# A change to a kernel

A Trainium2 kernel in raw Bass. Each change is traced through the code before it is run; then its result is given, and at the end why.

## The inputs

The reference program's inputs, by name, type and shape:

~~~text
L0_attn_x: float32 [2, 1024, 128]
L0_attn_Wq: float32 [4, 128, 128]
L0_attn_bq: float32 [4, 128]
L0_attn_Wk: float32 [4, 128, 128]
L0_attn_bk: float32 [4, 128]
L0_attn_Wv: float32 [4, 128, 128]
L0_attn_bv: float32 [4, 128]
L0_attn_Wo: float32 [4, 128, 128]
L0_attn_bo: float32 [4, 128]
L0_attn_u_bias: float32 [4, 16, 8]
L0_attn_W1: float32 [4, 512, 128]
L0_attn_b1: float32 [4, 512]
L0_attn_W2: float32 [4, 128, 512]
L0_attn_b2: float32 [4, 128]
L0_attn_ln1_w: float32 [4, 128]
L0_attn_ln1_b: float32 [4, 128]
L0_attn_ln2_w: float32 [4, 128]
L0_attn_ln2_b: float32 [4, 128]
L0_ffn_w_router: float32 [8, 128]
L0_ffn_W1: float32 [8, 512, 128]
L0_ffn_b1: float32 [8, 512]
L0_ffn_W2: float32 [8, 128, 512]
L0_ffn_b2: float32 [8, 128]
L0_ffn_Ws1: float32 [512, 128]
L0_ffn_bs1: float32 [512]
L0_ffn_Ws2: float32 [128, 512]
L0_ffn_bs2: float32 [128]
~~~

## The kernel

This version passes the check below. Parts that the changes do not touch are left out, as marked.

~~~python
import concourse.bass as bass
from concourse import mybir
from contextlib import ExitStack
import numpy as np
F32 = mybir.dt.float32
BF16 = mybir.dt.bfloat16
I32 = mybir.dt.int32
ALU = mybir.AluOpType
ACT = mybir.ActivationFunctionType
AX = mybir.AxisListType
B, S, D = 2, 1024, 128
L, NH, DH = 4, 16, 8
FF, E = 512, 8
P = 128
QT = S // P
BLK = 512
NB = S // BLK
TB = BLK // P
G = 4
NQ = NH // G
FT = FF // P
NT = B * QT
EXPERTS = E + 1
# ... lines 24 to 26 left out
EPS_OUT, EPS_LAYER = 1e-5, 1e-6
# ... lines 28 to 35 left out
UNITS = [(0, 0), (0, 3), (0, 1), (0, 2), (1, 0), (1, 5), (1, 1), (1, 7), (1, 2), (1, 6), (1, 3), (1, 4)]
CHUNKS = [(1, 0, 256), (3, 0, 512), (4, 0, 512), (5, 0, 512), (0, 0, 128), (2, 0, 384), (5, 512, 256),
          (6, 0, 512), (6, 512, 384), (7, 0, 512), (4, 512, 128), (7, 512, 512)]
NU = len(UNITS)
# ... lines 40 to 44 left out
RING = 4
V_COLS = DH + 1
A_USES, A_ACT, A_DVE = 10, 8, 2
A_POOL, A_SPLIT, A_SUB = 4, 6, 3
D_USES, D_ACT, D_DVE = 16, 12, 4
NEWTON = 3
LN_OPS = 2 * QT + 2 + 4 * NEWTON
VA, VD = 8, 8
# ... lines 53 to 57 left out
D_UP, D_GELU = (21, 25), 29
D_DOWN = ((31, 31, 31, 31), (32, 33, 34, 35))
A_STATS, A_AGGR, A_NEWTON, A_CENTRE = (36, 37), 38, 39, (42, 43)
A_BLOCK = (44, 49)
A_HIGH, A_MIDDLE = (2, 4, 4), (4, 6, 6)
# ... lines 63 to 68 stand in the diff
    return t >= TB * b
def span(u):
    b, t = UNITS[u]
    first = max(0, t - TB * b) * P
    return first, BLK - first
MASKED = [u for u in range(NU) if diagonal(u)]
def build(nc, x_d, wa_d, va_d, wd_d, vd_d, rows_d, wr_d, we_d, be_d, ident_d, identb_d, maskb_d, rot_d, kst_d,
          out_d):
    ctx = ExitStack()
    with ctx:
        def sb(name, shape, dt=F32):
            return ctx.enter_context(nc.sbuf_tensor(name, shape, dt))
        def sem(name):
            return ctx.enter_context(nc.semaphore(name))
        scratch = nc.dram_tensor("split_scratch", [B, 3, 3, D, S], BF16, kind="Internal").ap()
        q_stack = sb("q_stack", [P, NQ, G, S], BF16)
        k_stack = sb("k_stack", [P, NQ, G, S], BF16)
        probs = sb("probs", [P, RING, G, BLK])
# ... lines 87 to 99 left out
        vd = sb("vd", [P, VD])
# ... lines 101 to 107 left out
        stats = sb("stats", [P, NT, 6])
        moments = sb("moments", [P, NT, 2])
        var = sb("var", [P, NT])
        rstd = sb("rstd", [P, NT])
        newton = sb("newton", [P, NT])
        ident = sb("ident", [P, P])
        ident_b = sb("ident_b", [P, P], BF16)
        mask_b = sb("mask_b", [P, P], BF16)
        acc = sb("acc", [P, NT, D])
# ... lines 117 to 122 stand in the diff
        wr = sb("wr", [P, E])
        b2_rows = sb("b2_rows", [EXPERTS, D])
        logit = sb("logit", [P, NT, E])
        prob_e = sb("prob_e", [P, NT, E])
        rank = sb("rank", [P, NT, E])
        cmp = sb("cmp", [P, NT, E])
        one_col = sb("one_col", [P, NT])
        gates = sb("gates", [P, NT, EXPERTS])
        gates_e = sb("gates_e", [P, EXPERTS, NT])
        flat = work[:, :, :, :].rearrange("p a b c -> p (a b c)")
        x2_t = flat[:, 0:NT * P]
        gates_t = flat[0:EXPERTS, NT * P:2 * NT * P]
        def bank(name):
            return ctx.enter_context(nc.psum_tensor(name, [P, 512], F32))
        bank_max = [bank("bank_max0"), bank("bank_max1")]
        bank_score = [bank("bank_score0"), bank("bank_score1")]
        bank_pv = [bank("bank_pv0"), bank("bank_pv1")]
        bank_small = bank("bank_small")
        bank_proj = bank("bank_proj")
        const_in = sem("const_in")
        x_in = sem("x_in")
# ... lines 144 to 149 left out
        score_ready = sem("score_ready")
# ... lines 151 to 166 left out
        a_pool = [sem(f"a_pool{n}") for n in range(NB)]
        a_normed, d_normed = sem("a_normed"), sem("d_normed")
        d_ready, d_act, d_dve = sem("d_ready"), sem("d_act"), sem("d_dve")
        d_gelu = sem("d_gelu")
        bias_added = sem("bias_added")
        ln_a, ln_d, ln_x = sem("ln_a"), sem("ln_d"), sem("ln_x")
        x_normed = sem("x_normed")
        xt_ready, xt_read = sem("xt_ready"), sem("xt_read")
        router_done, router = sem("router_done"), sem("router")
        router_exp = sem("router_exp")
        gates_ready, gates_read = sem("gates_ready"), sem("gates_read")
        b2_ready, b2_read = sem("b2_ready"), sem("b2_read")
# ... lines 179 to 185 stand in the diff
        def n_exp(q, u, g):
            return (q * NU + u) * G + g + 1 + 2
        def n_mask(q, u):
            return q * len(MASKED) + MASKED.index(u) + 1
        def n_pv(q, u):
            return q * NU + u + 1 + RING
        def n_pv_read(q, b):
            return q * NB + b + 1 + NB
        def n_max(v, g):
            return v * G + g + 1
        def n_max_done(v, g):
# ... lines 197 to 202 stand in the diff
            for what, dst, row, runs in ((0, q_stack, 0, Q_RUNS), (1, q_stack, REL, Q_RUNS),
                                         (2, k_stack, 0, K_RUNS)):
                for first, count, step in runs:
                    parts = scratch[b, first:first + (count if step else 1), what, ch, :]\
                        .rearrange("i (d g) t -> i d (g t)", g=G)
                    n = count * DH
                    sp.dma_start(dst[row:row + n, s, :, :].rearrange("p g t -> p (g t)"),
                                 parts.broadcast_to((count, DH, G * S))).then_inc(stack_in[s], 16)
                    row += n
        N_STACK = 16 * 3 * len(Q_RUNS)
        def load_shift(sp, q, s, par):
            sp.wait_ge(neg_done, q * 2 + 2)
            for i in range(2):
                sp.dma_start(q_stack[SHIFT + i:SHIFT + i + 1, s, :, :].rearrange("o g (t c) -> o (g t) c", c=P),
                             neg_top[:, par, i, :]).then_inc(shift_in[s], 16)
        def store_split(sp, H):
# ... lines 219 to 221 left out
            for n in range(NB):
                for what, ready in ((0, 0), (1, 2), (2, 1)):
                    sp.wait_ge(a_pool[n], H[0] * A_POOL + 2 + ready + 1)
# ... lines 225 to 235 left out
        def load_d_weights(sp, l):
# ... lines 237 to 242 left out
            sp.dma_start(wo[:, :], w[:, 0:D]).then_inc(wd_in, 16)
            sp.dma_start(w1[:, :], w[:, D:D + FF]).then_inc(wd_in, 16)
            sp.dma_start(w2[:, :, :].rearrange("p a n -> p (a n)"), w[:, D + FF:D + 2 * FF]).then_inc(wd_in, 16)
            sp.dma_start(vd[:, :], v).then_inc(wd_in, 16)
            sp.dma_start(rows[:, :, :].rearrange("p a n -> p (a n)"), r.broadcast_to((P, 2 * D)))\
              .then_inc(wd_in, 16)
        N_WA, N_WD = 32, 80
        def sp_half(sp, H, b, layer, before=True, more=True):
            nxt = (H + 1, 1 - b)
            if more and b == 1:
                for done, count in ((a_act, A_ACT), (a_dve_n, A_DVE), (a_ready, A_USES)):
                    sp.wait_ge(done, (H + 1) * count)
# ... lines 255 to 261 stand in the diff
                load_stacks(sp, nxt, 0)
            load_shift(sp, H * NQ + 3, 3, 1)
            if more:
                sp.wait_ge(score_ready, n_score(H * NQ + 1, NU - 1, G - 1))
                load_stacks(sp, nxt, 1)
                sp.wait_ge(score_ready, n_score(H * NQ + 2, NU - 1, G - 1))
                load_stacks(sp, nxt, 2)
                load_shift(sp, H * NQ + 4, 0, 0)
                sp.wait_ge(score_ready, n_score(H * NQ + 3, NU - 1, G - 1))
                load_stacks(sp, nxt, 3)
            if before and b == 0:
                for done, count in ((d_dve, D_DVE), (d_gelu, NB), (bias_added, 2 * NB)):
                    sp.wait_ge(done, H * count)
                    sp.sem_inc(passed, 1)
                load_d_weights(sp, layer)
        def statistics(dve, chain, base, src, t0, n, eps, stages=(0, 1, 2, 3)):
            for half in range(2):
                if half in stages:
                    for t in range(half * n // 2, (half + 1) * n // 2):
                        nc.vector.bn_stats(stats[:, t, :], src[:, t0 + t, :]).then_inc(chain, 1)
            if 2 in stages:
                dve.wait_ge(chain, base + n)
                dve.sem_inc(passed, 1)
                for t in range(n):
                    nc.vector.bn_aggr(moments[:, t, :], stats[:, t, :]).then_inc(chain, 1)
            if 3 in stages:
                first_root(dve, chain, base, n, eps)
                newton_steps(dve, nc.vector, chain, base, n)
# ... lines 290 to 308 left out
        def centre(dst, src, t, ts):
            return nc.vector.tensor_scalar(dst[:, t, :], src[:, ts, :], moments[:, t, 0:1], rstd[:, t:t + 1],
                                           ALU.subtract, ALU.mult)
        def norm_steps(dve, p, H, b, chain, places, normed):
            stat, aggr, newt, cent = places
            stages = [i for i, at in enumerate((*stat, aggr)) if p == at]
# ... lines 315 to 318 left out
            for n in range(NB):
                if p == cent[n]:
                    if n == 0:
                        dve.wait_ge(chain, (H + 1) * LN_OPS)
                    for t in range(n * TB, (n + 1) * TB):
                        last = centre(centred, h, t, b * QT + t)
# ... lines 325 to 354 left out
        def a_pe(pe, p, H, b, layer, first=False):
            for n in range(NB):
# ... lines 357 to 375 left out
                else:
                    for t in range(TB):
                        tt = n * TB + t
                        last = nc.tensor.matmul(bank_proj[:, t * P:(t + 1) * P], xn_t[:, tt * P:(tt + 1) * P],
# ... lines 380 to 382 left out
        def a_act_steps(act, p, H, b, layer):
            for n in range(NB):
                j = p - A_BLOCK[n]
                pool = H * A_POOL + 1
                if 0 <= j < 5 and j != 2:
# ... lines 388 to 392 left out
                    if j == 0:
                        nc.scalar.activation(xn_t[:, n * BLK:(n + 1) * BLK], bank_proj[:, :], ACT.Identity,
                                             bias=va[:, 6:7], scale=va[:, 5:6]).then_inc(a_act, 1)
# ... lines 396 to 436 left out
        def d_pe(pe, p, H, b, layer, last_half=False):
            for n in range(NB):
                tok = slice(n * TB, (n + 1) * TB)
                if p == D_CONTEXT[n]:
# ... lines 441 to 449 left out
                    for t in range(TB):
                        last = nc.tensor.transpose(bank_proj[:, t * P:(t + 1) * P],
# ... lines 452 to 454 left out
                if p == D_WO[n]:
# ... lines 456 to 458 left out
                    for t in range(TB):
                        tt = n * TB + t
                        last = nc.tensor.matmul(bank_proj[:, t * P:(t + 1) * P], d_t[:, tt * P:(tt + 1) * P],
                                                wo[:, :], start=True, stop=True)
                    last.then_inc(d_ready, 1)
                if p == D_TURN[n]:
# ... lines 465 to 467 left out
                    else:
                        pe.wait_ge(d_dve, H * D_DVE + 2)
                    for t in range(TB):
                        last = nc.tensor.transpose(bank_proj[:, t * P:(t + 1) * P], centred[:, n * TB + t, :],
                                                   ident[:, :])
                    last.then_inc(d_ready, 1)
                f = p - D_UP[n]
                if 0 <= f < FT:
                    pe.wait_ge(d_act, H * D_ACT + 4 + FT * n + f)
                    nc.tensor.matmul(bank_proj[:, :], w1[:, f * P:(f + 1) * P], d_t[:, n * BLK:(n + 1) * BLK],
                                     start=True, stop=True).then_inc(d_ready, 1)
                for t in range(TB):
                    if p != D_DOWN[n][t]:
                        continue
                    if t == 0:
                        pe.wait_ge(d_gelu, H * NB + n + 1)
# ... lines 484 to 494 stand in the diff
                    if n == 0:
                        act.wait_ge(wd_in, (layer + 1) * N_WD)
                    act.wait_ge(d_ready, H * D_USES + n + 1)
                    nc.scalar.activation(d_t[:, blk], bank_proj[:, :], ACT.Identity, bias=vd[:, 0:1])\
                      .then_inc(d_act, 1)
                if p == D_TURN[n]:
                    act.wait_ge(d_ready, H * D_USES + 5 + n)
                    nc.scalar.activation(d_t[:, blk], bank_proj[:, :], ACT.Identity, bias=vd[:, 2:3],
                                         scale=vd[:, 1:2]).then_inc(d_act, 1)
# ... lines 504 to 514 stand in the diff
                nc.vector.tensor_tensor(dst, dst, bank_proj[:, :].rearrange("p (t c) -> p t c", t=TB), ALU.add)\
                  .then_inc(d_dve, 1)
            for n in range(NB):
                if p == D_WO[n]:
# ... lines 519 to 521 left out
                if p == D_STATS[n]:
                    dve.wait_ge(d_dve, H * D_DVE + n + 1)
                if p == D_DOWN[n][TB - 1]:
                    dve.wait_ge(bias_added, H * 2 * NB + NB + n + 1)
                    dve.wait_ge(d_ready, H * D_USES + 7 + FT * NB + n)
                    add_in(n)
                if p == A_STATS[n]:
                    dve.wait_ge(d_dve, H * D_DVE + NB + n + 1)
            norm_steps(dve, p, H, b, ln_d, (D_STATS, D_AGGR, D_NEWTON, D_CENTRE), d_normed)
        def d_pool_steps(pool, p, H, b, layer):
            if p == D_NEWTON:
                newton_steps(pool, nc.gpsimd, ln_d, H * LN_OPS, QT)
            for i, places in enumerate((D_ROW, D_ROW2)):
                for n in range(NB):
                    if p == places[n]:
                        if i == 0 and n == 0:
                            pool.wait_ge(wd_in, (layer + 1) * N_WD)
# ... lines 539 to 548 left out
        def pe_pass1(pe, H, v_rel):
            s, par, c = slot_of(v_rel)
# ... lines 551 to 565 left out
        def dve_pass1(dve, H, v_rel, midway=None):
            s, par, c = slot_of(v_rel)
# ... lines 568 to 626 left out
        def pe_pv(pe, q, b, s, u, halves=(0, 1)):
            blk, t = UNITS[u]
# ... lines 629 to 637 left out
            for i, (lo, hi) in enumerate(((0, cut), (cut, n))):
                if i not in halves or lo == hi:
                    continue
                for g in range(G):
                    last = nc.tensor.matmul(bank_pv[blk][32 * g:32 * g + V_COLS, first + lo:first + hi],
# ... lines 643 to 645 left out
                if i == 1:
                    last.then_inc(pv_done, 1)
        def act_pv_out(act, q, blk):
            act.wait_ge(pv_done, n_pv(q, LAST_OF[blk]))
            act.wait_ge(small_ready, n_small(q - 1, 2 * blk))
            nc.scalar.activation(context_raw[:, blk, :], bank_pv[blk][:, :], ACT.Copy).then_inc(pv_read, 1)
        def pe_tail(pe, q, blk, before):
            pe.wait_ge(pv_read, n_pv_read(q, blk))
            pe.wait_ge(small_read, before)
            for t in range(TB):
                last = nc.tensor.transpose(bank_small[:, t * P:(t + 1) * P], context_raw[:, blk, t * P:(t + 1) * P],
                                           ident[:, :])
            last.then_inc(small_ready, 1)
        def dve_tail(dve, q, s, blk, ready):
            dve.wait_ge(small_ready, ready)
            got = bank_small[:, :].rearrange("p (t g c) -> p t g c", t=TB, g=G)
            nc.vector.reciprocal(rden[:, :, :], got[:, :, :, DH]).then_inc(rden_done, 1)
            dve.wait_ge(rden_done, q * NB + blk + 1)
# ... lines 664 to 669 stand in the diff
        def pe_half(pe, H, b, layers, before=True, more=True):
            def place(p):
                if before:
# ... lines 673 to 678 stand in the diff
                    scores = pe_scores(pe, H, s, u)
                    v_rel = s * NU + u + AHEAD
                    maxes = pe_pass1(pe, H, v_rel) if v_exists(more, v_rel) else [None] * G
                    def pv(half):
                        if u >= LAG:
                            pe_pv(pe, q, b, s, u - LAG, half)
                        elif s > 0 or before:
                            pe_pv(pe, q - 1, b if s else 1 - b, (s - 1) % NQ, u - LAG + NU, half)
                    late = before and 2 * (s * NU + u) == D_GELU + 1
# ... lines 688 to 702 left out
                    if u == TOP and (more or s < NQ - 1):
# ... lines 704 to 706 left out
                    if not late:
                        place(2 * (s * NU + u) + 1)
        def act_half(act, H, b, layers, before=True, more=True):
            def place(p):
                if before:
# ... lines 712 to 717 stand in the diff
                    act_exps(act, H, s, u, lambda: place(2 * (s * NU + u)))
                    if u == RAW0:
                        act_pv_out(act, q, 0)
                    if u == RAW1 and (s > 0 or before):
                        act_pv_out(act, q - 1, 1)
                    place(2 * (s * NU + u) + 1)
        def dve_half(dve, H, b, layers, before=True, more=True):
            def place(p):
                if before:
# ... lines 727 to 732 stand in the diff
                    v_rel = s * NU + u + AHEAD
                    if v_exists(more, v_rel):
                        dve_pass1(dve, H, v_rel, lambda: place(2 * (s * NU + u)))
                    else:
                        place(2 * (s * NU + u))
                    if u == TAIL0:
                        dve_tail(dve, q, s, 0, n_small(q, 0))
                    if u == TOP and (more or s < NQ - 1):
# ... lines 741 to 745 left out
        def pool_half(pool, H, b, layers, before=True, more=True):
# ... lines 747 to 751 left out
            for s in range(NQ):
                for u in range(NU):
# ... lines 754 to 756 left out
                    place(2 * (s * NU + u) + 1)
        def run_halves(eng, half):
            half(eng, 0, 0, (0, 0, 0), before=False)
            with eng.Fori(0, L - 1) as l:
                half(eng, l * 2 + 1, 1, (l, l, l + 1))
                half(eng, l * 2 + 2, 0, (l, l + 1, l + 1))
# ... lines 763 to 780 stand in the diff
            for s in range(NQ):
                sp.sem_inc(stack_in[s], 16)
            sp.sem_inc(shift_in[NQ - 1], 16)
            for dst, src in ((ident[:, :], ident_d), (ident_b[:, :], identb_d), (mask_b[:, :], maskb_d),
                             (rot[:, :, :], rot_d), (wr[:, :], wr_d), (b2_rows[:, :], be_d[:, 0:D]),
                             (be[:, :, :], be_d[:, D:D + FF].rearrange("e (p f) -> p e f", p=P))):
                sp.dma_start(dst, src).then_inc(const_in, 16)
            for s in range(NQ):
                for g in range(G):
                    sp.dma_start(k_stack[REL:ROWS, s, g, :], kst_d).then_inc(const_in, 16)
            load_d_weights(sp, 0)
            store_split(sp, (0, 0))
            for s in range(NQ):
                load_stacks(sp, (0, 0), s)
            load_shift(sp, 0, 0, 0)
# ... lines 796 to 807 stand in the diff
                    sp.dma_start(we[:, par, :], we_d[bass.ds(i * 2 + par + 2, 1)].rearrange("o p n -> (o p) n"))\
                      .then_inc(we_in[par], 16)
            sp.wait_ge(down_ready, (E - 1) * (NB * B) + 2)
            sp.dma_start(we[:, 0, :], we_d[E]).then_inc(we_in[0], 16)
            sp.wait_ge(finished, 1)
            sp.dma_start(out_d.rearrange("b (t p) c -> p (b t) c", p=P), acc[:, :, :]).then_inc(out_done, 16)
            sp.wait_ge(out_done, 16)
        @block.gpsimd
        def _(pool):
            for n in range(NB):
                pool.sem_inc(a_pool[n], 1)
# ... lines 819 to 825 stand in the diff
            act.sem_inc(exp_done, 2)
            act.sem_inc(pv_read, 2)
            for p in range(PLACES):
# ... lines 829 to 865 stand in the diff
            pe.sem_inc(small_ready, 2)
            pe.wait_ge(const_in, N_CONST)
            pe.wait_ge(init_done, INIT)
            for p in range(PLACES):
                a_pe(pe, p, 0, 0, 0, first=True)
            for v in range(AHEAD):
                for item in pe_pass1(pe, 0, v):
                    pe_pass1_one(pe, item)
                if v == NU - 1:
                    pe_top(pe, 0, 0, None)
# ... lines 876 to 939 stand in the diff
        @block.vector
        def _(dve):
            nc.vector.memset(values[:, :, :, :, DH:V_COLS], 1.0).then_inc(init_done, 1)
            for b in bank_pv:
                nc.vector.memset(b[:, :], 0.0).then_inc(init_done, 1)
            nc.vector.memset(gates[:, :, E:E + 1], 1.0).then_inc(init_done, 1)
            nc.vector.memset(gates_e[:, E, :], 1.0).then_inc(init_done, 1)
            dve.sem_inc(max_done, 2)
            dve.sem_inc(small_read, 2)
            dve.wait_ge(x_in, 16)
            statistics(dve, ln_x, 0, h, 0, NT, EPS_OUT)
            n_x = LN_OPS + 2 * QT
            dve.wait_ge(ln_x, n_x)
            for t in range(NT):
                centre(h, h, t, t).then_inc(ln_x, 1)
            dve.wait_ge(ln_x, n_x + NT)
            dve.wait_ge(const_in, N_CONST)
            for p in range(PLACES):
                a_dve(dve, p, 0, 0, 0)
            for v in range(AHEAD):
                dve_pass1(dve, 0, v)
# ... lines 961 to 1029 stand in the diff
                    expert(e, par)
            take_gates(E, 0, slice(E, E + 1))
            expert(E, 0)
            dve.wait_ge(acc_done, EXPERTS * 4 + 2)
            nc.vector.scalar_tensor_tensor(acc[:, :, :], acc[:, :, :], MOE_SCALE, h[:, :, :], ALU.mult, ALU.add)\
# ... lines 1035 to 1040 left out
def constants():
# ... lines 1042 to 1054 left out
    ident = np.eye(P, dtype=np.float32)
    mask = np.where(np.arange(P)[None, :] > np.arange(P)[:, None], np.float32(NEG), np.float32(0))
    return ident, bf16_bits(ident), bf16_bits(mask), rot, bf16_bits(kst)
def kernel(**inp):
# ... lines 1059 to 1061 left out
    A = {k[8:]: v for k, v in a.items() if k.startswith("L0_attn_")}
# ... lines 1063 to 1069 left out
    tiles = lambda w: np.swapaxes(t(w).reshape(w.shape[0], FT, P, D), 1, 2).reshape(w.shape[0], P, FT * D)
    wd = np.concatenate([t(A["Wo"]), t(A["W1"]), tiles(A["W2"])], axis=2)
    vd = np.concatenate([np.stack([A["bv"], A["ln2_w"], A["ln2_b"]], axis=2),
# ... lines 1073 to 1076 left out
    we = np.concatenate([w1, w2], axis=2)
    b1 = np.concatenate([M["b1"], M["bs1"][None]], axis=0).reshape(EXPERTS, FT, P)
    b2 = np.concatenate([M["b2"], M["bs2"][None]], axis=0)
    be = np.concatenate([b2, np.swapaxes(b1, 1, 2).reshape(EXPERTS, FF)], axis=1)
# ... lines 1081 to 1094 left out
~~~

## The check

Each version is built for the chip and then run in the instruction-level simulator with its race detector on. The run must end, and the outputs must be finite and agree with the reference within bounds. A version can fail by a data race, a semaphore race, a deadlock, NaN or inf, wrong values, a read of memory that it has not written, or a refusal by the build. The simulator fills memory that was never written with NaN and refuses most reads of bytes that still belong to an earlier tile.

## Change 1, to the kernel above

~~~diff
--- before.py
+++ after.py
@@ -63,6 +63,13 @@
 A_SUBS = (3, 3, 5)
 A_ADDS = (5, 5, 7, 7)
 PLACES = A_BLOCK[1] + A_ADDS[-1] + 1
+F_ADD, F_STATS, F_AGGR, F_ROOT, F_CENTRE = 40, (42, 43), 44, 45, 46
+F_TURN, F_ROUTER, F_CHAIN = (50, 51), 52, 53
+ROUTER_STEPS = 5 + 3 * E + 3
+F_GATES = (F_CHAIN + ROUTER_STEPS, F_CHAIN + ROUTER_STEPS + 1)
+F_B2 = (F_GATES[1] + 1, F_GATES[1] + 2)
+F_PLACES = F_B2[1] + 1
+UP_AT, GELU_AT, DOWN_AT, ACC_AT = (0, 5, 12, 28), (0, 5, 12, 30), (7, 14, 30, 36), (9, 20, 32, 36)
 ORDER = np.arange(P).reshape(NQ, G, DH).transpose(0, 2, 1).reshape(P)
 def diagonal(u):
     b, t = UNITS[u]
@@ -117,6 +124,11 @@
         we = sb("we", [P, 2, 2 * FF])
         inner = [acc[:, :, :].rearrange("p a b -> p (a b)").rearrange("p (f n) -> p f n", f=FT),
                  we[:, :, :].rearrange("p a b -> p (a b)").rearrange("p (f n) -> p f n", f=FT)]
+        k_flat = k_stack[:, :, :, :].rearrange("p s g t -> p (s g t)").bitcast(F32)
+        inner_last = [k_flat[:, n * FT * BLK:(n + 1) * FT * BLK].rearrange("p (f n) -> p f n", f=FT)
+                      for n in range(NB)]
+        x_again = q_stack[:, 0, :, :].rearrange("p g t -> p (g t)").bitcast(F32)\
+            .rearrange("p (t c) -> p t c", c=D)
         be = sb("be", [P, EXPERTS, FT])
         b1_now = sb("b1_now", [P, 2, FT])
         gate_now = sb("gate_now", [P, 2, NT])
@@ -179,7 +191,7 @@
         we_in = [sem("we_in0"), sem("we_in1")]
         up_ready, gelu_done = sem("up_ready"), sem("gelu_done")
         down_ready, acc_done = sem("down_ready"), sem("acc_done")
-        gate_copied = sem("gate_copied")
+        gate_copied, gates_late = sem("gate_copied"), sem("gates_late")
         finished, out_done = sem("finished"), sem("out_done")
         def n_score(q, u, g):
             return (q * NU + u) * G + g + 1
@@ -197,6 +209,7 @@
             return v * G + g + 1 + 2
         def n_small(q, k):
             return q * 3 + k + 4
+        xv = x_d.rearrange("b (t p) c -> p (b t) c", p=P)
         def load_stacks(sp, H, s):
             b = H[1]
             ch = slice(s * G * DH, (s + 1) * G * DH)
@@ -255,7 +268,14 @@
                     sp.sem_inc(passed, 1)
                 load_a_weights(sp, layer + 1)
             load_shift(sp, H * NQ + 1, 1, 1)
+            if not more:
+                sp.wait_ge(score_ready, n_score(H * NQ, NU - 1, G - 1))
+                sp.dma_start(x_again, xv).then_inc(x_in, 16)
             load_shift(sp, H * NQ + 2, 2, 0)
+            if not more:
+                sp.wait_ge(d_dve, H * D_DVE)
+                for e in range(2):
+                    sp.dma_start(we[:, e, :], we_d[e]).then_inc(we_in[e], 16)
             if more:
                 store_split(sp, nxt)
                 sp.wait_ge(score_ready, n_score(H * NQ, NU - 1, G - 1))
@@ -484,11 +504,12 @@
                         if n:
                             pe.wait_ge(d_dve, H * D_DVE + 3)
                     for f in range(FT):
-                        last = nc.tensor.matmul(bank_proj[:, t * P:(t + 1) * P], inner[n][:, f, t * P:(t + 1) * P],
+                        last = nc.tensor.matmul(bank_proj[:, t * P:(t + 1) * P], (inner_last if last_half else inner)[n][:, f, t * P:(t + 1) * P],
                                                 w2[:, f, :], start=f == 0, stop=f == FT - 1)
                     if t == TB - 1:
                         last.then_inc(d_ready, 1)
-        def d_act_steps(act, p, H, b, layer):
+        def d_act_steps(act, p, H, b, layer, last_half=False):
+            values_in = inner_last if last_half else inner
             for n in range(NB):
                 blk = slice(n * BLK, (n + 1) * BLK)
                 if p == D_CONTEXT[n]:
@@ -504,11 +525,11 @@
                 f = p - D_UP[n]
                 if 0 <= f < FT:
                     act.wait_ge(d_ready, H * D_USES + 7 + FT * n + f)
-                    nc.scalar.activation(inner[n][:, f, :], bank_proj[:, :], ACT.Identity, bias=vd[:, 3 + f:4 + f])\
+                    nc.scalar.activation(values_in[n][:, f, :], bank_proj[:, :], ACT.Identity, bias=vd[:, 3 + f:4 + f])\
                       .then_inc(d_act, 1)
                 if p == D_GELU:
                     act.wait_ge(d_act, H * D_ACT + 4 + FT * NB)
-                    nc.scalar.activation(inner[n][:, :, :], inner[n][:, :, :], ACT.Gelu).then_inc(d_gelu, 1)
+                    nc.scalar.activation(values_in[n][:, :, :], values_in[n][:, :, :], ACT.Gelu).then_inc(d_gelu, 1)
         def d_dve_steps(dve, p, H, b):
             def add_in(n):
                 dst = h[:, b * QT + n * TB:b * QT + (n + 1) * TB, :]
@@ -664,6 +685,150 @@
             nc.vector.tensor_tensor(context[:, blk * TB:(blk + 1) * TB, s * G:(s + 1) * G, :], got[:, :, :, 0:DH],
                                     rden[:, :, :].unsqueeze(3).broadcast_to((P, TB, G, DH)), ALU.mult)\
               .then_inc(small_read, 1)
+        N_X = 2 * NT + 2 + 4 * NEWTON + NT
+        def f_pe(pe, p, fb):
+            def last_of(products):
+                for last in products:
+                    pass
+                return last
+            for n in range(NB):
+                tiles = [(t, fb * QT + n * TB + t) for t in range(TB)]
+                if p == F_TURN[n]:
+                    pe.wait_ge(x_normed, NB * fb + n + 1)
+                    if n:
+                        pe.wait_ge(xt_read, NB * fb + n)
+                    last_of(nc.tensor.transpose(bank_proj[:, t * P:(t + 1) * P], acc[:, tt, :], ident[:, :])
+                            for t, tt in tiles).then_inc(xt_ready, 1)
+                if p == F_GATES[n]:
+                    pe.wait_ge(router, (fb + 1) * ROUTER_STEPS)
+                    if n:
+                        pe.wait_ge(gates_read, NB * fb + n)
+                    last_of(nc.tensor.transpose(bank_proj[0:EXPERTS, t * P:(t + 1) * P], gates[:, tt, :],
+                                                ident[:, :]) for t, tt in tiles).then_inc(gates_ready, 1)
+                if p == F_B2[n]:
+                    pe.wait_ge(gates_read, NB * (fb + 1))
+                    if n:
+                        pe.wait_ge(b2_read, NB * fb + n)
+                    last_of(nc.tensor.matmul(bank_proj[:, t * P:(t + 1) * P], gates_t[:, tt * P:(tt + 1) * P],
+                                             b2_rows[:, :], start=True, stop=True)
+                            for t, tt in tiles).then_inc(b2_ready, 1)
+            if p == F_ROUTER:
+                pe.wait_ge(xt_read, NB * (fb + 1))
+                last_of(nc.tensor.matmul(bank_proj[:, t * E:(t + 1) * E],
+                                         x2_t[:, (fb * QT + t) * P:(fb * QT + t + 1) * P], wr[:, :],
+                                         start=True, stop=True) for t in range(QT)).then_inc(router_done, 1)
+        def f_act(act, p, fb):
+            for n in range(NB):
+                m = NB * fb + n
+                blk = slice(m * BLK, (m + 1) * BLK)
+                if p == F_TURN[n]:
+                    if m == 0:
+                        for a in a_pool:
+                            act.wait_ge(a, 2 * L * A_POOL + 1)
+                    act.wait_ge(xt_ready, m + 1)
+                    nc.scalar.activation(x2_t[:, blk], bank_proj[:, :], ACT.Copy).then_inc(xt_read, 1)
+                if p == F_GATES[n]:
+                    act.wait_ge(gates_ready, m + 1)
+                    nc.scalar.activation(gates_t[:, blk], bank_proj[0:EXPERTS, :], ACT.Copy).then_inc(gates_read, 1)
+                if p == F_B2[n]:
+                    act.wait_ge(b2_ready, m + 1)
+                    nc.scalar.activation(acc[:, m * TB:(m + 1) * TB, :],
+                                         bank_proj[:, :].rearrange("p (t c) -> p t c", t=TB), ACT.Copy)\
+                      .then_inc(b2_read, 1)
+            if p == F_CHAIN + 2:
+                act.wait_ge(router, fb * ROUTER_STEPS + 2)
+                mine = slice(fb * QT, (fb + 1) * QT)
+                nc.scalar.activation(prob_e[:, mine, :], logit[:, mine, :], ACT.Exp).then_inc(router_exp, 1)
+        def f_dve(dve, p, fb):
+            base = N_X + fb * (1 + LN_OPS)
+            mine = slice(fb * QT, (fb + 1) * QT)
+            if p == F_ADD:
+                dve.wait_ge(x_in, 32)
+                nc.vector.tensor_tensor(h[:, mine, :], h[:, mine, :], x_again[:, mine, :], ALU.add).then_inc(ln_x, 1)
+            if p == F_STATS[0]:
+                dve.wait_ge(ln_x, base + 1)
+            stages = [i for i, at in enumerate((*F_STATS, F_AGGR, F_ROOT)) if p == at]
+            if stages:
+                statistics(dve, ln_x, base + 1, h, fb * QT, QT, EPS_OUT, stages)
+            if 0 <= p - F_CENTRE < 4:
+                if p == F_CENTRE:
+                    dve.wait_ge(ln_x, base + 1 + LN_OPS)
+                for t in range(2 * (p - F_CENTRE), 2 * (p - F_CENTRE) + 2):
+                    last = nc.vector.tensor_scalar(acc[:, fb * QT + t, :], h[:, fb * QT + t, :],
+                                                   moments[:, t, 0:1], rstd[:, t:t + 1], ALU.subtract, ALU.mult)
+                if (p - F_CENTRE) % 2:
+                    last.then_inc(x_normed, 1)
+            k = p - F_CHAIN
+            if 0 <= k < ROUTER_STEPS:
+                if k == 0:
+                    dve.wait_ge(router_done, fb + 1)
+                else:
+                    dve.wait_ge(router, fb * ROUTER_STEPS + k)
+                if k == 2:
+                    dve.wait_ge(router_exp, fb + 1)
+                router_step(k, mine).then_inc(router, 1)
+        def router_step(k, mine):
+            got = bank_proj[:, 0:QT * E].rearrange("p (t e) -> p t e", e=E)
+            wide = one_col[:, mine].unsqueeze(2).broadcast_to((P, QT, E))
+            pr, rk, cm = prob_e[:, mine, :], rank[:, mine, :], cmp[:, mine, :]
+            if k == 0:
+                return nc.vector.tensor_reduce(one_col[:, mine], got, AX.X, ALU.max)
+            if k == 1:
+                return nc.vector.tensor_tensor(logit[:, mine, :], got, wide, ALU.subtract)
+            if k == 2:
+                return nc.vector.tensor_reduce(one_col[:, mine], pr, AX.X, ALU.add)
+            if k == 3:
+                return nc.vector.reciprocal(one_col[:, mine], one_col[:, mine])
+            if k == 4:
+                return nc.vector.tensor_tensor(pr, pr, wide, ALU.mult)
+            o, part = divmod(k - 5, 3)
+            if o < E:
+                other = prob_e[:, mine, o:o + 1]
+                if part == 0 and o == 0:
+                    return nc.vector.memset(rk, 0.0)
+                if part == 0:
+                    return nc.vector.tensor_tensor(cmp[:, mine, 0:o], other.broadcast_to((P, QT, o)),
+                                                   prob_e[:, mine, 0:o], ALU.is_gt)
+                if part == 1:
+                    return nc.vector.tensor_tensor(cmp[:, mine, o:E], other.broadcast_to((P, QT, E - o)),
+                                                   prob_e[:, mine, o:E], ALU.is_ge)
+                return nc.vector.tensor_tensor(rk, rk, cm, ALU.add)
+            if part == 0:
+                return nc.vector.tensor_scalar(cm, rk, 2.5, None, ALU.is_lt)
+            if part == 1:
+                return nc.vector.tensor_tensor(gates[:, mine, 0:E], cm, pr, ALU.mult)
+            return nc.vector.tensor_copy(gates_e[:, 0:E, mine], gates[:, mine, 0:E].rearrange("p t e -> p e t"))
+        up_banks = [bank_score[0], bank_score[1], bank_max[0], bank_max[1]]
+        down_banks = bank_pv
+        FIRST_TILES = [(0, 0), (0, 1), (1, 0), (1, 1), (0, 2), (0, 3), (1, 2), (1, 3)]
+        def up(pe, k, par, n):
+            for f in range(FT):
+                pe.wait_ge(gelu_done, k * FT + f + 1)
+                nc.tensor.matmul(up_banks[f][:, :], we[:, par, f * P:(f + 1) * P],
+                                 x2_t[:, n * BLK:(n + 1) * BLK], start=True, stop=True).then_inc(up_ready, 1)
+        def gelu(act, k, par, n):
+            act.wait_ge(down_ready, k + 1)
+            for f in range(FT):
+                act.wait_ge(up_ready, k * FT + f + 1)
+                nc.scalar.activation(probs[:, 2 + n % 2, f, :], up_banks[f][:, :], ACT.Gelu_apprx_tanh,
+                                     bias=b1_now[:, par, f:f + 1]).then_inc(gelu_done, 1)
+        def down(pe, k, par, n):
+            pe.wait_ge(gelu_done, k * FT + FT + 4)
+            pe.wait_ge(acc_done, k + 1)
+            for t in range(TB):
+                for f in range(FT):
+                    last = nc.tensor.matmul(down_banks[n % 2][:, t * P:(t + 1) * P],
+                                            probs[:, 2 + n % 2, f, t * P:(t + 1) * P],
+                                            we[:, par, FF + f * D:FF + (f + 1) * D],
+                                            start=f == 0, stop=f == FT - 1)
+            last.then_inc(down_ready, 1)
+        def add_up(dve, k, par, n):
+            dve.wait_ge(down_ready, k + 3)
+            for t in range(TB):
+                tt = n * TB + t
+                last = nc.vector.scalar_tensor_tensor(acc[:, tt, :], down_banks[n % 2][:, t * P:(t + 1) * P],
+                                                      gate_now[:, par, tt:tt + 1], acc[:, tt, :], ALU.mult, ALU.add)
+            last.then_inc(acc_done, 1)
         RAW0, TAIL0, TOP, RAW1, TAIL1 = 6, 8, 9, 2, 3
         def v_exists(more, v_rel):
             return more or v_rel < NQ * NU
@@ -673,6 +838,8 @@
                     d_pe(pe, p, H - 1, 1 - b, layers[0])
                 if more:
                     a_pe(pe, p, H + 1, 1 - b, layers[2])
+                else:
+                    f_pe(pe, p, 0)
             for s in range(NQ):
                 for u in range(NU):
                     q = H * NQ + s
@@ -712,6 +879,8 @@
                     d_act_steps(act, p, H - 1, 1 - b, layers[0])
                 if more:
                     a_act_steps(act, p, H + 1, 1 - b, layers[2])
+                else:
+                    f_act(act, p, 0)
             for s in range(NQ):
                 for u in range(NU):
                     q = H * NQ + s
@@ -727,6 +896,8 @@
                     d_dve_steps(dve, p, H - 1, 1 - b)
                 if more:
                     a_dve(dve, p, H + 1, 1 - b, layers[2])
+                else:
+                    f_dve(dve, p, 0)
             for s in range(NQ):
                 for u in range(NU):
                     q = H * NQ + s
@@ -763,18 +934,12 @@
             half(eng, 2 * L - 1, 1, (L - 1, L - 1, L - 1), more=False)
         LAST = 2 * L - 1
         LAST_Q = 2 * L * NQ - 1
-        up_banks = [bank_score[0], bank_score[1], bank_max[0], bank_max[1]]
-        down_banks = bank_pv
         INIT = 5
-        ROUTER_STEPS = 5 + 3 * E + 3
         N_CONST = 16 * (7 + NQ * G)
         WE = 2 * FF
-        up_banks = [bank_score[0], bank_score[1], bank_max[0], bank_max[1]]
-        down_banks = bank_pv
         block = ctx.enter_context(nc.Block())
         @block.sync
         def _(sp):
-            xv = x_d.rearrange("b (t p) c -> p (b t) c", p=P)
             sp.dma_start(h[:, :, :], xv).then_inc(x_in, 16)
             load_a_weights(sp, 0)
             sp.sem_inc(split_out, 16)
@@ -796,12 +961,10 @@
             def half(sp, H, b, layers, before=True, more=True):
                 sp_half(sp, H, b, layers[1], before, more)
             run_halves(sp, half)
-            sp.wait_ge(d_dve, 2 * L * D_DVE)
-            sp.dma_start(probs[:, 0:2, :, :].rearrange("p a g n -> p (a g n)")[:, 0:NT * D]
-                         .rearrange("p (t c) -> p t c", c=D), xv).then_inc(x_in, 16)
-            for e in range(2):
-                sp.dma_start(we[:, e, :], we_d[e]).then_inc(we_in[e], 16)
-            with sp.Fori(0, E // 2 - 1) as i:
+            for e, tiles in ((0, 6), (1, 8)):
+                sp.wait_ge(down_ready, tiles + 2)
+                sp.dma_start(we[:, e, :], we_d[e + 2]).then_inc(we_in[e], 16)
+            with sp.Fori(1, E // 2 - 1) as i:
                 for par in range(2):
                     sp.wait_ge(down_ready, (i * 2 + par + 1) * (NB * B) + 2)
                     sp.sem_inc(passed, 1)
@@ -819,7 +982,7 @@
             for p in range(PLACES):
                 a_pool_steps(pool, p, 0, 0)
             run_halves(pool, pool_half)
-            for p in range(PLACES):
+            for p in range(DOWN_AT[-1] + 1):
                 d_pool_steps(pool, p, LAST, 1, L - 1)
         @block.scalar
         def _(act):
@@ -829,37 +992,28 @@
                 a_act_steps(act, p, 0, 0, 0)
             run_halves(act, act_half)
             act_pv_out(act, LAST_Q, 1)
-            for p in range(PLACES):
-                d_act_steps(act, p, LAST, 1, L - 1)
             act.sem_inc(gelu_done, 4)
-            for n in range(4):
-                act.wait_ge(xt_ready, n + 1)
-                nc.scalar.activation(x2_t[:, n * 512:(n + 1) * 512], bank_max[n % 2][:, :], ACT.Copy)\
-                  .then_inc(xt_read, 1)
-            act.wait_ge(router, 2)
-            nc.scalar.activation(prob_e[:, :, :], logit[:, :, :], ACT.Exp).then_inc(router_exp, 1)
-            for n in range(4):
-                act.wait_ge(gates_ready, n + 1)
-                nc.scalar.activation(gates_t[:, n * 512:(n + 1) * 512], bank_max[n % 2][0:EXPERTS, :], ACT.Copy)\
-                  .then_inc(gates_read, 1)
-            for n in range(4):
-                act.wait_ge(b2_ready, n + 1)
-                nc.scalar.activation(acc[:, n * TB:(n + 1) * TB, :],
-                                     bank_max[n % 2][:, :].rearrange("p (t c) -> p t c", t=TB), ACT.Copy)\
-                  .then_inc(b2_read, 1)
-            def expert(e, par, col):
+            act.wait_ge(gate_copied, 2)
+            for p in range(DOWN_AT[-1] + 1):
+                d_act_steps(act, p, LAST, 1, L - 1, last_half=True)
+                for k in range(4):
+                    if p == GELU_AT[k]:
+                        gelu(act, k, *FIRST_TILES[k])
+            for p in range(F_GATES[0]):
+                f_act(act, p, 1)
+            for k in range(4, 8):
+                gelu(act, k, *FIRST_TILES[k])
+            for p in range(F_GATES[0], F_PLACES):
+                f_act(act, p, 1)
+            def expert(e, par):
                 for n in range(NB * B):
-                    act.wait_ge(down_ready, e * 4 + n + 1)
-                    for f in range(FT):
-                        act.wait_ge(up_ready, e * 16 + 4 * n + f + 1)
-                        nc.scalar.activation(probs[:, 2 + n % 2, f, :], up_banks[f][:, :], ACT.Gelu_apprx_tanh,
-                                             bias=b1_now[:, par, f:f + 1]).then_inc(gelu_done, 1)
-            with act.Fori(0, E // 2) as i:
+                    gelu(act, e * 4 + n, par, n)
+            with act.Fori(1, E // 2) as i:
                 for par in range(2):
                     act.wait_ge(gate_copied, i * 2 + par + 1)
-                    expert(i * 2 + par, par, None)
+                    expert(i * 2 + par, par)
             act.wait_ge(gate_copied, E + 1)
-            expert(E, 0, None)
+            expert(E, 0)
         @block.tensor
         def _(pe):
             pe.sem_inc(pv_done, RING)
@@ -876,64 +1030,36 @@
             run_halves(pe, pe_half)
             for u in range(NU - LAG, NU):
                 pe_pv(pe, LAST_Q, 1, NQ - 1, u)
+            pe.sem_inc(down_ready, 2)
+            for par in range(2):
+                pe.wait_ge(we_in[par], 16)
             pe_tail(pe, LAST_Q, 1, n_small(LAST_Q, 2) - 2)
-            for p in range(PLACES):
+            for p in range(DOWN_AT[-1] + 1):
                 d_pe(pe, p, LAST, 1, L - 1, last_half=True)
-            pe.sem_inc(down_ready, 2)
-            for n in range(4):
-                pe.wait_ge(x_normed, n + 1)
-                if n >= 2:
-                    pe.wait_ge(xt_read, n - 1)
-                for t in range(TB):
-                    last = nc.tensor.transpose(bank_max[n % 2][:, t * P:(t + 1) * P], acc[:, n * TB + t, :],
-                                               ident[:, :])
-                last.then_inc(xt_ready, 1)
-            pe.wait_ge(xt_read, 4)
-            for t in range(NT):
-                last = nc.tensor.matmul(bank_proj[:, t * E:(t + 1) * E], x2_t[:, t * P:(t + 1) * P], wr[:, :],
-                                        start=True, stop=True)
-            last.then_inc(router_done, 1)
-            pe.wait_ge(router, ROUTER_STEPS)
-            for n in range(4):
-                if n >= 2:
-                    pe.wait_ge(gates_read, n - 1)
-                for t in range(TB):
-                    last = nc.tensor.transpose(bank_max[n % 2][0:EXPERTS, t * P:(t + 1) * P],
-                                               gates[:, n * TB + t, :], ident[:, :])
-                last.then_inc(gates_ready, 1)
-            pe.wait_ge(gates_read, 4)
-            for n in range(4):
-                if n >= 2:
-                    pe.wait_ge(b2_read, n - 1)
-                for t in range(TB):
-                    tt = n * TB + t
-                    last = nc.tensor.matmul(bank_max[n % 2][:, t * P:(t + 1) * P], gates_t[:, tt * P:(tt + 1) * P],
-                                            b2_rows[:, :], start=True, stop=True)
-                last.then_inc(b2_ready, 1)
-            pe.wait_ge(b2_read, 4)
-            def up(e, par, n):
-                for f in range(FT):
-                    pe.wait_ge(gelu_done, e * 16 + 4 * n + f + 1)
-                    nc.tensor.matmul(up_banks[f][:, :], we[:, par, f * P:(f + 1) * P],
-                                     x2_t[:, n * 512:(n + 1) * 512], start=True, stop=True).then_inc(up_ready, 1)
-            def down(e, par, n):
-                pe.wait_ge(gelu_done, e * 16 + 4 * n + FT + 4)
-                pe.wait_ge(acc_done, e * 4 + n + 1)
-                for t in range(TB):
-                    for f in range(FT):
-                        last = nc.tensor.matmul(down_banks[n % 2][:, t * P:(t + 1) * P],
-                                                probs[:, 2 + n % 2, f, t * P:(t + 1) * P],
-                                                we[:, par, FF + f * D:FF + (f + 1) * D],
-                                                start=f == 0, stop=f == FT - 1)
-                last.then_inc(down_ready, 1)
+                for k in range(4):
+                    if p == UP_AT[k]:
+                        up(pe, k, *FIRST_TILES[k])
+                    if p == DOWN_AT[k]:
+                        down(pe, k, *FIRST_TILES[k])
+            for p in range(F_GATES[0]):
+                f_pe(pe, p, 1)
+            up(pe, 4, *FIRST_TILES[4])
+            for k in range(5, 8):
+                up(pe, k, *FIRST_TILES[k])
+                if k < 7:
+                    down(pe, k - 1, *FIRST_TILES[k - 1])
+            for p in range(F_GATES[0], F_PLACES):
+                f_pe(pe, p, 1)
+            for k in range(6, 8):
+                down(pe, k, *FIRST_TILES[k])
             def expert(e, par, arrived):
                 pe.wait_ge(we_in[par], arrived)
-                up(e, par, 0)
+                up(pe, e * 4, par, 0)
                 for n in range(1, NB * B):
-                    up(e, par, n)
-                    down(e, par, n - 1)
-                down(e, par, NB * B - 1)
-            with pe.Fori(0, E // 2) as i:
+                    up(pe, e * 4 + n, par, n)
+                    down(pe, e * 4 + n - 1, par, n - 1)
+                down(pe, e * 4 + NB * B - 1, par, NB * B - 1)
+            with pe.Fori(1, E // 2) as i:
                 for par in range(2):
                     expert(i * 2 + par, par, i * 16 + 16)
             expert(E, 0, 16 * (E // 2 + 1))
@@ -961,69 +1087,36 @@
                 if v == NU - 1:
                     dve_top(dve, None, 0, 0, 3)
             run_halves(dve, dve_half)
+            for e in range(2):
+                nc.vector.tensor_copy(b1_now[:, e, :].unsqueeze(1), be[:, e:e + 1, :])
+                nc.vector.tensor_copy(gate_now[:, e, 0:QT].unsqueeze(1), gates_e[:, e:e + 1, 0:QT])\
+                  .then_inc(gate_copied, 1)
             dve_tail(dve, LAST_Q, NQ - 1, 1, n_small(LAST_Q, 2) - 1)
-            for p in range(PLACES):
+            dve.sem_inc(acc_done, 2)
+            dve.wait_ge(gate_copied, 2)
+            dve.wait_ge(b2_read, NB)
+            for p in range(DOWN_AT[-1] + 1):
                 d_dve_steps(dve, p, LAST, 1)
-            dve.wait_ge(x_in, 32)
-            x_again = probs[:, 0:2, :, :].rearrange("p a g n -> p (a g n)")[:, 0:NT * D]\
-                .rearrange("p (t c) -> p t c", c=D)
-            nc.vector.tensor_tensor(h[:, :, :], h[:, :, :], x_again, ALU.add).then_inc(ln_x, 1)
-            n_x += NT + 1
-            dve.wait_ge(ln_x, n_x)
-            statistics(dve, ln_x, n_x, h, 0, NT, EPS_OUT)
-            dve.wait_ge(ln_x, n_x + LN_OPS + 2 * QT)
-            for t in range(NT):
-                last = centre(acc, h, t, t)
-                if t % TB == TB - 1:
-                    last.then_inc(x_normed, 1)
-            count = [0]
-            def step(ins):
-                ins.then_inc(router, 1)
-                count[0] += 1
-                dve.wait_ge(router, count[0])
-            dve.wait_ge(router_done, 1)
-            got = bank_proj[:, 0:NT * E].rearrange("p (t e) -> p t e", e=E)
-            step(nc.vector.tensor_reduce(one_col[:, :], got, AX.X, ALU.max))
-            step(nc.vector.tensor_tensor(logit[:, :, :], got, one_col[:, :].unsqueeze(2).broadcast_to((P, NT, E)),
-                                         ALU.subtract))
-            dve.wait_ge(router_exp, 1)
-            step(nc.vector.tensor_reduce(one_col[:, :], prob_e[:, :, :], AX.X, ALU.add))
-            step(nc.vector.reciprocal(one_col[:, :], one_col[:, :]))
-            step(nc.vector.tensor_tensor(prob_e[:, :, :], prob_e[:, :, :],
-                                         one_col[:, :].unsqueeze(2).broadcast_to((P, NT, E)), ALU.mult))
-            for o in range(E):
-                other = prob_e[:, :, o:o + 1]
-                last = None
-                if o > 0:
-                    last = nc.vector.tensor_tensor(cmp[:, :, 0:o], other.broadcast_to((P, NT, o)),
-                                                   prob_e[:, :, 0:o], ALU.is_gt)
-                if last is not None:
-                    step(last)
-                else:
-                    step(nc.vector.memset(rank[:, :, :], 0.0))
-                step(nc.vector.tensor_tensor(cmp[:, :, o:E], other.broadcast_to((P, NT, E - o)), prob_e[:, :, o:E],
-                                             ALU.is_ge))
-                step(nc.vector.tensor_tensor(rank[:, :, :], rank[:, :, :], cmp[:, :, :], ALU.add))
-            step(nc.vector.tensor_scalar(cmp[:, :, :], rank[:, :, :], 2.5, None, ALU.is_lt))
-            step(nc.vector.tensor_tensor(gates[:, :, 0:E], cmp[:, :, :], prob_e[:, :, :], ALU.mult))
-            step(nc.vector.tensor_copy(gates_e[:, 0:E, :], gates[:, :, 0:E].rearrange("p t e -> p e t")))
-            assert count[0] == ROUTER_STEPS
-            dve.sem_inc(acc_done, 2)
-            dve.wait_ge(b2_read, 4)
+                for k in range(4):
+                    if p == ACC_AT[k]:
+                        add_up(dve, k, *FIRST_TILES[k])
+            for p in range(F_PLACES):
+                f_dve(dve, p, 1)
+            for e in range(2):
+                nc.vector.tensor_copy(gate_now[:, e, QT:NT].unsqueeze(1), gates_e[:, e:e + 1, QT:NT])\
+                  .then_inc(gates_late, 1)
+            dve.wait_ge(gates_late, 2)
+            dve.wait_ge(b2_read, NB * B)
+            for k in range(4, 8):
+                add_up(dve, k, *FIRST_TILES[k])
             def expert(e, par):
                 for n in range(NB * B):
-                    dve.wait_ge(down_ready, e * 4 + n + 3)
-                    for t in range(TB):
-                        tt = n * TB + t
-                        last = nc.vector.scalar_tensor_tensor(acc[:, tt, :], down_banks[n % 2][:, t * P:(t + 1) * P],
-                                                              gate_now[:, par, tt:tt + 1], acc[:, tt, :], ALU.mult,
-                                                              ALU.add)
-                    last.then_inc(acc_done, 1)
+                    add_up(dve, e * 4 + n, par, n)
             def take_gates(e, par, at):
                 nc.vector.tensor_copy(b1_now[:, par, :].unsqueeze(1), be[:, at, :])
                 nc.vector.tensor_copy(gate_now[:, par, :].unsqueeze(1), gates_e[:, at, :]).then_inc(gate_copied, 1)
                 dve.wait_ge(gate_copied, e + 1)
-            with dve.Fori(0, E // 2) as i:
+            with dve.Fori(1, E // 2) as i:
                 for par in range(2):
                     e = i * 2 + par
                     take_gates(e, par, bass.ds(e, 1))
~~~

### Trace

1. The diff, hunk by hunk.
- Constants: F places 40 to 88, interleave places UP_AT, GELU_AT, DOWN_AT, ACC_AT.
- New views: `inner_last` over `k_stack`, `x_again` over `q_stack` slot 0. New semaphore `gates_late`. `xv` moves up.
- `sp_half`: with `more=False` it loads `x_again` and both `we` halves.
- `d_pe`, `d_act_steps`: `last_half` selects `inner_last`.
- New `f_pe`, `f_act`, `f_dve`, `router_step`: normalisation and router per batch through `bank_proj`.
- `up`, `gelu`, `down`, `add_up` become functions; experts 0 and 1 run in `FIRST_TILES` order.
- The half functions call the F steps when `more` is false.
- Tails: SP refills `we`; ACT, PE and DVE run D steps of LAST up to place 36 with expert tiles, then F steps for fb=1 and tiles 4 to 7. Pool also stops at 36. Expert loops start at i=1.

2. Do the views fit? `q_stack` slot 0 holds G*S*2 = 8192 bytes per partition, which is 2048 fp32 = NT*D. `k_flat` has 8192 fp32, and two `inner_last` pieces take 4096 (slots 0 and 1). The `x_again` load waits `n_score(H * NQ, NU - 1, G - 1)`, the last score of slot 0, and no later `load_shift` of this half writes slot 0. `inner_last` is written only after PE's LAST D products, behind all scores. Both are in bounds and ordered.

3. Can the `we` load hit `inner[1]`? It waits `d_dve >= H * D_DVE`, which includes both down additions of half H-1 (`add_in` waits the final `d_ready`). All readers of `inner[1]` are finished. The second half's D steps use `inner_last`, so neither `we` nor `acc` is clobbered. The centring of fb=0 into `acc` is at places 46 to 49, after DVE's place 35 waited for the down products that read `inner[0]`.

4. `bank_proj` in the last half. F_CHAIN = 53, ROUTER_STEPS = 5+24+3 = 32, F_GATES = (85, 86), F_B2 = (87, 88); the half has 96 places, so all fit. F_TURN[0] waits `x_normed`, which DVE raises after its last `add_in`. F_GATES[0] waits for 32 router steps, F_B2[0] for `gates_read`. Is the last b2 read finished before PE's context transposes of LAST? PE first waits in `pe_tail` for `pv_read` of LAST_Q block 1, raised by an ACT instruction behind the b2 copy; the Trainium skill gives ScalarE a strict FIFO queue. That order stands.

5. `work`: `x2_t` is first written after both `a_pool` reach 2*L*A_POOL+1. Its other users are in left-out lines and cannot be judged.

6. Expert pipeline. `gelu(k)` waits `down_ready >= k+1`, meaning down(k-2) is done; slots `2 + n % 2` for FIRST_TILES alternate 0,1,0,1,0,1,0,1, so no slot is reused early. Tiles k=0 and k=2 add to the same `acc` tiles: down(2) waits `acc_done >= 3`, which is 2 plus add_up(0), and add_up(2) waits `down_ready >= 5`. k=8 follows k=2 on tile 0: down(8) waits `acc_done >= 9`, which covers add_up(2), and add_up(8) waits `down_ready >= 11`. `up(k)` waits `k*4+f+1`, with 4 seeded, so each bank was read by gelu(k-1, f).

7. Can the tail stall? PE down(2) at 30 needs add_up(0), at DVE place 9. ACT gelu(3) at 30 needs down(1), at PE place 14. After the F places, gelu(7) needs `down_ready >= 8`, given by down(5), which PE issues before the F_GATES places. down(6) needs `acc_done >= 7`, add_up(4), which waits only for `b2_read` 4. No cycle. SP: `we` half 0 refills after 6 downs (expert 0 is k=0,1,4,5), half 1 after 8. The loop at i=1, par 0 waits 14, 12 downs. The final `we_in[0]` is 5*16 = 80. Counts agree.

8. `ln_x` counts: N_X = 32+2+12+16 = 62, and the initial statistics take 46, plus 16 centrings = 62. Batch base is 62 or 93, with 1 addition and 30 LN operations each. Consistent.

9. Same-engine order on DVE for `h`. For LAST, `add_in(1)` runs at place D_DOWN[1][3] = 35, writes `h` tiles 12 to 15 and raises `d_dve` to 8*4. The wait for it is `if p == A_STATS[n]: dve.wait_ge(d_dve, H * D_DVE + NB + n + 1)`, with A_STATS = (36, 37). The new loop is `range(DOWN_AT[-1] + 1)`, places 0 to 36. Place 36 waits for 7*4+3 = 31; place 37, waiting for 32, is never reached. The old loop over PLACES did reach it.
For fb=0 the equivalent wait runs inside the half, where place 37 exists, before F_ADD = 40.

10. Does anything else order that write before F_ADD of fb=1? DVE next runs add_up(3) at 36, waiting `down_ready >= 6`. down(3) needs `gelu_done` 20 and `acc_done >= 4`, meaning add_up(1) from place 20; neither follows `add_in(1)`. Then f_dve(40) waits `x_in` 32, a DMA from the previous half, and reads `h[:, 8:16, :]`. No wait covers the 32nd `d_dve` increment. The Trainium skill says a Vector read after write on the same engine is not made safe by the automatic drain after each op; this pair needs a wait or an explicit drain. Four intervening additions may hide this on silicon, but they give no semaphore order.

11. Same-engine order on `gates_e`. `router_step` 31 copies into `gates_e[:, 0:E, mine]`. `f_dve` waits `router` only before a step, at `fb * ROUTER_STEPS + k`; after k=31 it waits for nothing, while the removed `step` waited after every one. For fb=0 the read comes after `dve_tail` of LAST_Q block 0, waiting on PE's `small_ready`; PE passed place 85 with its wait for router 32, probably ahead of that tail (its exact place is left out). For fb=1, places 85 to 88 issue nothing on DVE, so the very next instruction is `tensor_copy(gate_now[:, 0, QT:NT]..., gates_e[:, 0:1, QT:NT])`. It reads just-written bytes with `router` 64 never awaited. The two are an adjacent producer and consumer on DVE, and the Trainium skill reports stale reads for some such pairs.

12. Weighing. Capacity, expert counts, bank reuse and progress hold on the printed lines. Two read-after-write pairs on DVE lost their waits: `h` tiles 12 to 15 from place 35 to F_ADD, met first, and `gates_e` to `gate_now` for the second batch. Neither depends on the schedule for being unordered. A detector that accepts in-order DVE completion would let both through, but the kernel's consistent waits on `router`, `rden_done` and `d_dve` suggest otherwise. The forecast is a data race.

Verdict before the run: it fails with a data race (chance of passing: 12 in 100).

### Result

The version failed with a data race.

~~~text
RaceCondition: Single-core race (core 0)
READ(h) without proper synchronization with prior op WRITE(h) which is DVE instruction #2450, but this READ is only synchronized with DVE instructions through #2445.
Prior Instruction I-19182 : DVE TensorTensor wait:S[d_ready]>=128 out=[dt.float32@h_set+1536:[[2048, 128], [1, 512]]] in=[dt.float32@h_set+1536:[[2048, 128], [1, 512]], dt.float32@bank_proj_set:[[512, 128], [1, 512]]] op=AluOpType.add  update:S[d_dve]++1
Current Instruction I-19190 : DVE TensorTensor wait:S[x_in]>=32 out=[dt.float32@h_set+1024:[[2048, 128], [1, 1024]]] in=[dt.float32@h_set+1024:[[2048, 128], [1, 1024]], dt.float32@q_stack_set+1024:[[8192, 128], [1, 1024]]] op=AluOpType.add  update:S[ln_x]++1
~~~

## Trying a fix

Step 9 found it: I-19182, DVE #2450, raises `d_dve` to 32 at place 35; I-19190 at `F_ADD` waits only for `x_in` 32, covered through #2445. Mended after the D loop. The same slip from step 11 is mended at both `gates_e` reads.

~~~diff
--- before.py
+++ after.py
@@ -1088,4 +1088,5 @@
                     dve_top(dve, None, 0, 0, 3)
             run_halves(dve, dve_half)
+            dve.wait_ge(router, ROUTER_STEPS)
             for e in range(2):
                 nc.vector.tensor_copy(b1_now[:, e, :].unsqueeze(1), be[:, e:e + 1, :])
@@ -1101,6 +1102,8 @@
                     if p == ACC_AT[k]:
                         add_up(dve, k, *FIRST_TILES[k])
+            dve.wait_ge(d_dve, 2 * L * D_DVE)
             for p in range(F_PLACES):
                 f_dve(dve, p, 1)
+            dve.wait_ge(router, 2 * ROUTER_STEPS)
             for e in range(2):
                 nc.vector.tensor_copy(gate_now[:, e, QT:NT].unsqueeze(1), gates_e[:, e:e + 1, QT:NT])\
~~~

The wait for `d_dve` 2*4*4 = 32 covers both LAST additions before `h` is read. `router` 32 and 64 cover both copies into `gates_e`. DVE itself has issued every counted increment, so no wait can stall and no count changes. The remaining risk is a second fault that the first one hid, in bank or `work` reuse resting on left-out lines; the printed waits on expert tiles recount cleanly. Chance of passing: 80 in 100.

The patched version passed the check.

The run confirms that the three waits order these reads for the detector; the patched version was not run on a chip. The patch cures the fault and keeps the whole change. The same wait for `d_dve` 32 at `F_ADD` in `f_dve` would also do, but only for `fb` 1: for `fb` 0 it would stand before the LAST additions that raise the count, and DVE would never pass it. The two `router` waits were never tested alone, so the run does not prove that the detector needs them.

## Why change 1 failed

The message reports the missing synchronization, and the Trainium skill's Vector engine page agrees that the DRAIN after each operation does not make a same-engine DVE read after write safe: it needs a wait or an explicit drain here, and issue order does not replace it. Before the change, the D loop over `range(PLACES)` reached place 37, whose wait covered the last addition, and `h` was read only after it.

On a chip the harm is unclear: `add_up(3)` puts four DVE operations between, and the skill's measurement found one intervening operation enough to remove stale reads. Not run.

The trace in hindsight. Steps 9 and 10 decided it and hold: the first found the dropped wait, the second closed the other routes and rightly noted that four additions lie between. Step 7's "waits only for `b2_read` 4" leaves out the waits for `gates_late` 2 and for `down_ready` 7, which `down(4)` meets before the F_GATES places; its finding of no cycle is unharmed.

Step 11's `gates_e` fault was not reported, since the run ended first; the patched version has waits against it, `router` at 32 and at 64. Its second pair is adjacent on DVE, so on a chip that one is the likelier harm, not run. For the first batch the step's "probably" rested on the left-out place of `pe_tail`, and step 5 on left-out users of `work`.

To carry over. When a loop over numbered places is shortened, list the waits at the dropped places and check that each later same-engine reader still has one for the last write. When a helper that waited after each step becomes one that waits before each step, check what waits for the final step.
